# A change to a kernel

A Trainium2 kernel in raw Bass. Each change is traced through the code before it is run; then its result is given, and at the end why.

## The inputs

From the reference program:

~~~python
kernel_name = 'mk_cond_resid_d2_seqx_r2_36115d'
_drawn_inputs = setup_inputs
def setup_inputs(seed: int=0):
    np.random.seed(seed)
    _w = jnp.asarray
    def _rec_inputs():
        import jax
        import jax.numpy as jnp
        _rk = jax.random.key(seed)
        x = -7.109e-05 + 0.9999 * jax.random.normal(jax.random.fold_in(_rk, 1), (32, 128, 1024), jnp.float32)
        _lenS = 128 - jax.random.randint(jax.random.fold_in(_rk, 7), (32,), 0, max(1, 128 // 4) + 1, jnp.int32)
        _lenS2 = 128 - jax.random.randint(jax.random.fold_in(_rk, 8), (32,), 0, max(1, 128 // 4) + 1, jnp.int32)
        itok_B_1_198 = jax.random.randint(jax.random.fold_in(_rk, 11), (32,), 1, 199, jnp.int32)
        cond_1 = jax.random.uniform(jax.random.fold_in(_rk, 12), (32, 1), jnp.float32, 0.0, 1.37214)
        return (x, itok_B_1_198, cond_1)
    x, itok_B_1_198, cond_1 = _rec_inputs()
    def _L0_cond_setup():
        import jax, jax.numpy as jnp
        import numpy as np
        B, C, T = (128, 128, 1024)
        S, D = (200, 128)
        key = jax.random.key(seed)
        k1, k2, k3 = jax.random.split(key, 3)
        x = jax.random.normal(k1, (B, C, T), dtype=jnp.float32)
        conditions = jax.random.randint(k2, (B,), 0, S, dtype=jnp.int64)
        weights = jax.random.normal(k3, (S, C, D), dtype=jnp.float32) / jnp.sqrt(jnp.float32(C))
        return {'x': x, 'conditions': conditions, 'weights': weights}
    _L0_cond_all = _L0_cond_setup()
    _L0_cond_in = {k: v for k, v in _L0_cond_all.items() if k in ('weights',)}
    del _L0_cond_all
    def _L1_cond_setup():
        import jax, jax.numpy as jnp
        import numpy as np
        B, S, D_MODEL, NHEAD = (4, 1024, 1024, 16)
        HEAD_DIM = D_MODEL // NHEAD
        key = jax.random.key(seed)
        ks = jax.random.split(key, 6)
        scale = 1.0 / np.sqrt(D_MODEL)
        return {'hidden_states': jax.random.normal(ks[0], (B, S, D_MODEL), dtype=jnp.float32), 'attention_precision': jax.random.uniform(ks[1], (B, 1, 1), dtype=jnp.float32, minval=0.5, maxval=2.0), 'Wq': jax.random.normal(ks[2], (D_MODEL, D_MODEL), dtype=jnp.float32) * scale, 'Wk': jax.random.normal(ks[3], (D_MODEL, D_MODEL), dtype=jnp.float32) * scale, 'Wv': jax.random.normal(ks[4], (D_MODEL, D_MODEL), dtype=jnp.float32) * scale, 'Wo': jax.random.normal(ks[5], (D_MODEL, D_MODEL), dtype=jnp.float32) * scale}
    _L1_cond_all = _L1_cond_setup()
    _L1_cond_in = {k: v for k, v in _L1_cond_all.items() if k in ('Wq', 'Wk', 'Wv', 'Wo')}
    del _L1_cond_all
    return {'x': x, 'itok_B_1_198': itok_B_1_198, 'cond_1': cond_1, 'L0_cond_weights': _L0_cond_in['weights'], 'L1_cond_Wq': _L1_cond_in['Wq'], 'L1_cond_Wk': _L1_cond_in['Wk'], 'L1_cond_Wv': _L1_cond_in['Wv'], 'L1_cond_Wo': _L1_cond_in['Wo']}
def setup_inputs(seed=0):
    import zlib
    import numpy as np
    out = dict(_drawn_inputs(seed))
    spreads = {}
    factors = {}
    for name, (base, spread) in spreads.items():
        noise = np.random.default_rng([zlib.crc32(name.encode()), seed]).standard_normal(out[name].shape)
        drawn = base * np.exp(spread * noise) if base else spread * noise
        out[name] = jnp.asarray(drawn.astype(out[name].dtype))
    for name, factor in factors.items():
        out[name] = (out[name] * factor).astype(out[name].dtype)
    return out
~~~

## The kernel

This version passes the check below. Parts that the changes do not touch are left out, as marked.

~~~python
from contextlib import ExitStack
import numpy as np
import concourse.bass as bass
from concourse import mybir
B, S, D, H, HD = 32, 128, 1024, 16, 64
GB = 4
NG = B // GB
T = GB * S
DC = D // 128
NC = 4
NW = 200
NEG = -3.0e38
NGRP = 2 * NG
STEPS = 64
PAIR = 28
NP = B // 2
T_SEV = 64
T_ATT = T_SEV + PAIR * (NP - 2)
T_END = T_ATT + NGRP * STEPS
N_OUT = GB * 2
T_PAIR = T_END + N_OUT * DC
NPAIR = (NG - 1) * GB // 2
T_OUT = T_PAIR + NPAIR * PAIR
TICK = 4
T_START = -14
GROUP = (7, 0, 1, 2, 3, 4, 5, 6, 6, 7, 0, 1, 2, 3, 4, 5)
class At:
    def __init__(self):
        self.due = {}
    def put(self, t, item):
        self.due.setdefault(round(t * TICK), []).append(item)
    def __call__(self, tick):
        return self.due.get(tick, ())
def cond_attention(nc, x, idx, cond, w0, wq, wk, wv, wo, mask_d, ident_d, out):
    f32, f32r, i32 = mybir.dt.float32, mybir.dt.float32r, mybir.dt.int32
    ACT, ALU, AX = mybir.ActivationFunctionType, mybir.AluOpType, mybir.AxisListType.X
    pe, act, dve, pool, sp = nc.tensor, nc.scalar, nc.vector, nc.gpsimd, nc.sync
    x1_d = nc.dram_tensor("x1_scratch", [B, 128, D], f32).ap()
    xth_d = nc.dram_tensor("xth_scratch", [NG, 128, DC * T], f32).ap()
    xtl_d = nc.dram_tensor("xtl_scratch", [NG, 128, DC * T], f32).ap()
    vh_d = nc.dram_tensor("vh_scratch", [2, NG, 128, GB * 512], f32).ap()
    vl_d = nc.dram_tensor("vl_scratch", [2, NG, 128, GB * 512], f32).ap()
    wh_d = nc.dram_tensor("wh_scratch", [4, 128, DC * 512], f32).ap()
    wl_d = nc.dram_tensor("wl_scratch", [4, 128, DC * 512], f32).ap()
    at_d = nc.dram_tensor("at_scratch", [NG, 128, DC * T], f32).ap()
    woh_d = nc.dram_tensor("woh_scratch", [8, 128, 4 * 512], f32).ap()
    wol_d = nc.dram_tensor("wol_scratch", [8, 128, 4 * 512], f32).ap()
    with ExitStack() as ctx:
        def sb(name, shape, dt=f32, where=ctx):
            return where.enter_context(nc.sbuf_tensor("t_" + name, shape, dt))
        def pb(name):
            return ctx.enter_context(nc.psum_tensor("p_" + name, [128, 512], f32))
        def sem(name):
            return ctx.enter_context(nc.semaphore(name))
# ... lines 55 to 60 left out
        XH = [sb("XH0", [128, DC, T], f32r)]
        XL = [sb("XL0", [128, DC, T], f32r)]
        WSH, WSL = [None] * 7, [None] * 7
        def slot(n, where):
            WSH[n] = sb(f"WSH{n}", [128, 4, 512], f32r, where)
            WSL[n] = sb(f"WSL{n}", [128, 4, 512], f32r, where)
        with ExitStack() as early:
            for n in range(3):
                slot(n, early)
            with nc.sbuf_tensor("t_W0a", [128, DC, 512], f32) as tile:
                W0 = [tile]
            slot(3, early)
        WH, WL = [], []
# ... lines 74 to 76 left out
        with ExitStack() as early:
            slot(4, early)
            with nc.sbuf_tensor("t_W0b", [128, DC, 512], f32) as tile:
# ... lines 80 to 85 left out
        with nc.sbuf_tensor("t_Y1", [128, DC, 256], f32) as tile:
            Y1 = tile
        VH = [sb("VH0", [128, GB, 512], f32r)]
        with nc.sbuf_tensor("t_R1", [128, 2, D], f32) as tile:
            R1 = tile
        VL = [sb("VL0", [128, GB, 512], f32r)]
        with ExitStack() as early:
            SH = sb("SH", [128, 4, 512], f32r, early)
            SL = sb("SL", [128, 4, 512], f32r, early)
        with ExitStack() as early:
            BH = sb("BH", [128, 4, 512], f32r, early)
            BL = sb("BL", [128, 4, 512], f32r, early)
        VH.append(sb("VH1", [128, GB, 512], f32r))
        VL.append(sb("VL1", [128, GB, 512], f32r))
        with ExitStack() as early:
            XR = sb("XR", [128, DC, 256], f32, early)
            with nc.sbuf_tensor("t_TS1", [128, 4, 512], f32) as tile:
                TS = [None, tile]
            GA = sb("GA", [128, 3, 512], f32, early)
            SUM = sb("SUM", [128, 3, 512], f32, early)
            VOH = [sb(f"VOH{n}", [128, 512], f32r, early) for n in range(2)]
            VOL = [sb(f"VOL{n}", [128, 512], f32r, early) for n in range(2)]
            with nc.sbuf_tensor("t_TS0", [128, 4, 512], f32) as tile:
                TS[0] = tile
            VR = sb("VR", [128, 2, 512], f32, early)
            PR = sb("PR", [128, 512], f32, early)
            PRH = sb("PRH", [128, 512], f32r, early)
            PRL = sb("PRL", [128, 512], f32r, early)
            XT = [sb(f"XT{n}", [128, D], f32, early) for n in range(3)]
# ... lines 115 to 119 left out
        WEH = sb("WEH", [128, 4, 512], f32r)
        WEL = sb("WEL", [128, 4, 512], f32r)
        xr = [sb(f"xr{n}", [128, D]) for n in range(2)]
        PT = sb("PT", [128, GB, 256])
        PP = sb("PP", [128, GB, 2, 128])
        with nc.sbuf_tensor("t_LATE", [128, 4, 512], f32) as tile:
            LATE = tile
        KH = sb("KH", [128, GB, 256], f32r)
        KL = sb("KL", [128, GB, 256], f32r)
        QH = sb("QH", [128, T], f32r)
        QL = sb("QL", [128, T], f32r)
        PTH = sb("PTH", [128, GB, 256], f32r)
        PTL = sb("PTL", [128, GB, 256], f32r)
        AT = sb("AT", [128, 2, 2, 128])
        with nc.sbuf_tensor("t_WR", [128, 2, 512], f32) as tile:
            WR = tile
        OH = sb("OH", [128, 512], f32r)
        OL = sb("OL", [128, 512], f32r)
        PJ = [pb(f"PJ{n}") for n in range(3)]
        SC = [pb("SC0"), pb("SC1")]
        PV = [pb("PV0"), pb("PV1")]
        LP = pb("LP")
        pe_q, pe_k, pe_v, pe_o = sem("q_block"), sem("k_block"), sem("v_block"), sem("o_block")
        pe_sc, pe_pv = sem("scores"), sem("values")
        pe_a, pe_b = sem("l0_product"), sem("l0_turned")
# ... lines 145 to 147 left out
        act_v, dve_v = sem("v_high"), sem("v_low")
        pool_wi, act_wh, pool_wl = sem("l0_w_plus"), sem("l0_w_high"), sem("l0_w_low")
        act_xh, dve_xl, pool_xl, act_x1 = sem("l0_x_high"), sem("l0_x_low_dve"), sem("l0_x_low_pool"), sem("l0_x1")
        act_X, act_XR, dve_X, dve_XR = sem("x_high"), sem("x_raw"), sem("x_low"), sem("x_raw_rest")
        dve_T, act_T, dve_TL, l_T = sem("wv_sum"), sem("wv_sum_high"), sem("wv_sum_low"), [sem(f"load_wv{n}") for n in range(2)]
# ... lines 153 to 156 left out
        l_W = [sem(f"load_wq_wk{n}") for n in range(4)]
        l_W_rest = [sem(f"load_wk_rest{n}") for n in range(2)]
        l_W1 = sem("load_first_columns")
        act_Y, dve_Y = sem("y_high"), sem("y_low")
        dve_s, dve_m, act_e, dve_r = sem("masked"), sem("row_max"), sem("exp"), sem("row_recip")
        pool_n, dve_t = sem("normed"), sem("p_turned")
        act_pt, pool_pt, act_at = sem("pt_high"), sem("pt_low"), sem("at_out")
        dve_out = sem("out_row")
        dve_ix, dve_beta, pool_z = sem("index"), sem("beta"), sem("zeroed")
        l_ix, l_ident, l_mask, l_cond = sem("load_ix"), sem("load_ident"), sem("load_mask"), sem("load_cond")
        l_x = [sem(f"load_x{n}") for n in range(4)]
        l_w0 = [sem(f"load_w0_{n}") for n in range(4)]
        l_wv = [sem(f"load_wv_chunk{n}") for n in range(16)]
        l_XH = [sem(f"load_xh{n}") for n in range(2)]
        l_XL = [sem(f"load_xl{n}") for n in range(2)]
        l_V = [sem(f"load_v{n}") for n in range(2)]
        l_y = [sem(f"load_y{n}") for n in range(2)]
        l_x1 = [sem(f"load_x1_{n}") for n in range(4)]
        s_x1 = [sem(f"store_x1_{n}") for n in range(4)]
        s_xt = [sem(f"store_xt{n}") for n in range(2)]
        s_V = [sem(f"store_v{n}") for n in range(2)]
        s_at = [sem(f"store_at{n}") for n in range(2)]
        s_out = [sem(f"store_out{n}") for n in range(4)]
        l_rows = [sem(f"load_wo_rows{n}") for n in range(4)]
        pool_T = sem("wo_sum")
        act_O, dve_O, s_O = sem("wo_high"), sem("wo_low"), sem("store_wo")
        l_O = [sem(f"load_wo{n}") for n in range(8)]
        l_yp = [sem(f"load_pair{n}") for n in range(2)]
        l_xp = [sem(f"load_pair_x1_{n}") for n in range(2)]
        s_op = [sem(f"store_pair{n}") for n in range(2)]
        pool_S, act_A, dve_A = sem("pair_sum"), sem("pair_high"), sem("pair_low")
        pe_R, act_f, dve_c, pool_x = sem("product"), sem("first_product"), sem("gathered"), sem("x1_plus")
        step_at, sc_at, pv_at = At(), At(), At()
        mask_at, exp_at, recip_at, norm_at, turn0_at, turn1_at, half_at, ptl_at, at_at = (At() for _ in range(9))
        q_ev, ql_ev, kh_ev, kl_ev, vh_ev, vl_ev, v_store = (At() for _ in range(7))
        w_high, w_low = At(), At()
        l0_load, l0_w, l0_wi, l0_wh, l0_wl, l0_xh, l0_xl, l0_a, l0_x1, l0_b, l0_X, l0_XL = (At() for _ in range(12))
        X_store, X_load, V_load, y_load, y_high, y_low = (At() for _ in range(6))
        order, bank_of, before = [], {}, {}
        def block(kind, item):
            bank_of[kind, item] = len(order) % 3
            before[kind, item] = order[-3] if len(order) >= 3 else None
            order.append((kind, item))
        for n in range(2 * GB):
            block("v", n)
            for d in range(DC):
                step_at.put(8 * n + d, ("v", n, d))
            vh_ev.put(8 * n + 8, n)
            vl_ev.put(8 * n + 8.75, n)
            v_store.put(8 * n + 9.75, n)
        for d in range(DC):
            w_high.put((-8.5, -7.75, -6, -5, -0.5, 0.5, 1.5, 2.5)[d], d)
            w_low.put((-7.5, -6.5, -5, -4, 0.5, 1.5, 2.5, 3.5)[d], d)
            w_high.put(4 + 2.75 * d, 8 + d)
            w_low.put(4.75 + 2.75 * d, 8 + d)
        def plan_l0(bb, p, lead, gap=(3, 5)):
            if bb >= GB:
                l0_load.put(p - 12, bb)
                l0_w.put(p - 9, bb)
            l0_wi.put(p - 2, bb)
            l0_wh.put(p - 1, bb)
            l0_wl.put(p - 0.5, bb)
            for h in range(2):
                q = p + lead * h
                l0_xh.put(q - 0.25 if not h else q - 1, (bb, h))
                l0_xl.put(q, (bb, h))
                l0_a.put(q + gap[0], (bb, h))
                l0_x1.put(q + gap[0] + 0.75, (bb, h))
                l0_b.put(q + gap[1], (bb, h))
                l0_X.put(q + gap[1] + 0.75, (bb, h))
                l0_XL.put(q + gap[1] + (2.75 if bb >= GB and not h else 1.75), (bb, h))
        l0_wi.put(-8, 0)
        l0_wh.put(-6.5, 0)
        l0_wl.put(-6, 0)
        for h in range(2):
            l0_xh.put(-10 + h, (0, h))
            l0_xl.put(-9.5 + h, (0, h))
            l0_a.put(-5.5 + h, (0, h))
            l0_x1.put(-4 + h, (0, h))
            l0_b.put(-3 + h, (0, h))
            l0_X.put(-2 + 0.75 * h, (0, h))
            l0_XL.put(-1.5 + h, (0, h))
        for b in range(1, GB):
            plan_l0(b, 8 * b - 9, 1)
        plan_l0(GB, 41, 4, (4, 7))
        plan_l0(GB + 1, 48, 4, (4, 7))
        for p in range(3, NP):
            t = T_SEV + PAIR * (p - 2)
            plan_l0(2 * p, t - 34, 6, (4, 7))
            plan_l0(2 * p + 1, t - 21, 6, (4, 7))
        T_load, T_add, T_high, T_low = At(), At(), At(), At()
        Z_add, S_high, S_low, r_at, g_at, P_at = (At() for _ in range(6))
        for c in range(4):
            T_load.put((10, 13, 31, 50)[c], c)
            for i in range(4):
                t = (24, 33, 43, 59)[c] + i
                T_add.put(t, (c, i))
                T_high.put(t + 1, (c, i))
                T_low.put(t + 2, (c, i))
        for p in range(2, NP):
            t = T_SEV + PAIR * (p - 2)
            X_store.put(t - 4, p)
            for i in range(4):
                Z_add.put(t + (-5, -3.5, -2, 1)[i], (p, i))
                S_high.put(t + (-1.5, 0.5, 3, 6)[i], (p, i))
                S_low.put(t + (-0.5, 1.5, 4, 7)[i], (p, i))
            for i in range(7):
                P_at.put(t + 4 * i, (p, i))
            r_at.put(t + 4.25, p)
            for i, d in enumerate((8, 16, 20, 24, 28)):
                g_at.put(t + d + 0.25, (p, i))
            for i, d in enumerate((12, 21, 25, 29)):
                n = 2 * GB + 4 * (p - 2) + i
                vh_ev.put(t + d + 0.25, n)
                vl_ev.put(t + d + 1, n)
                v_store.put(t + d + 2, n)
        for p in range(2):
            X_store.put(27 + p, p)
        def quiet(cell):
            return T_ATT + 16 * cell + 21 + 9.5
        p_load, p_split, W_load = At(), At(), At()
        for m in range(16):
            p_load.put(72 + 21 * m, m)
            p_split.put(80 + 21 * m, m)
        for m in range(16, 32):
            p_load.put(quiet(1) - 22 + 11 * (m - 16) if m < 18 else quiet(m - 16) + 2.5, m)
            p_split.put(quiet(m - 14), m)
        for n, t in enumerate((T_ATT - 23.5, T_ATT - 15.5)):
            W_load.put(t, n)
        for j in range(NGRP):
            t0 = T_ATT + STEPS * j
            for c in range(NC):
                n = 4 * j + c
                for i, kind in enumerate("qk"):
                    block(kind, n)
                    for d in range(DC):
                        step_at.put(t0 + 16 * c + 8 * i + d, (kind, n, d))
                done = t0 + 16 * c + 8
                late = 2.5 if n else 0
                q_ev.put(done + late, n)
                ql_ev.put(done + late + 1, n)
                done += 8
                kh_ev.put(done + 0.25, n)
                kl_ev.put(done + 1, n)
                a = done + 5
                for u in range(GB):
                    k = u // 2
                    sc_at.put(a + k, GB * n + u)
                    mask_at.put(a + 1 + 2 * k, GB * n + u)
                    exp_at.put(a + (2, 3, 4, 5)[u], GB * n + u)
                turn0_at.put(a + 8, n)
                turn1_at.put(a + 13, n)
                for k in range(2):
                    P = 2 * n + k
                    recip_at.put(a + 4 + 2 * k, P)
                    norm_at.put(a + 4.25 + 2 * k, P)
                    half_at.put(a + 14 + k, P)
                    ptl_at.put(a + 15 + 2 * k, P)
                    v = a + 17 + k if n == 4 * NGRP - 1 else a + 18 + 2 * k
                    for z in range(2):
                        pv_at.put(v, 2 * P + z)
                    at_at.put(v + (0.75 if n == 4 * NGRP - 1 else 5.25), P)
            if j and j != NG:
                X_load.put(T_ATT + 1 if j == 1 else t0 - STEPS + (20 if j == NG + 1 else 1), j)
            V_load.put(t0 + 9 if j == 0 else t0 - STEPS + 28, j)
        t = T_ATT + STEPS * (NG - 1)
        W_load.put(t + 57, 2)
        W_load.put(t + 64.5, 3)
        W1_load = At()
        W1_load.put(t + 3, 0)
        for b in range(GB):
            t = T_END - STEPS + 2 + 12 * b
            y_load.put(t, b)
            y_high.put(t + 9.5, b)
            y_low.put(t + 11, b)
        turns = [(b, half) for half in (1, 0) for b in range(GB)]
        x1_load = At()
        for o in range(N_OUT):
            x1_load.put(T_END - 12 + 3 * o if o < 4 else T_END + 8 * o - 20, o)
        O_PLACE = (0, 1, 2, 3, 0, 1, 3, 2)
        O_load, O_add, O_split, O_fetch = At(), At(), At(), At()
        def O_cell(m):
            return quiet(19 + 5 * m // 4)
# ... lines 340 to 351 left out
        for q in range(NPAIR):
            t = T_PAIR + PAIR * q
            early = t - PAIR
            yp_load.put(T_END + (24, 34)[q] if q < 2 else t - PAIR - 8, q)
            xp_load.put(t + 5 if q == 0 else t - PAIR + 8, q)
            for i in range(4):
                S_add.put(early + (1, 3, 7, 12)[i], (q, i))
# ... lines 359 to 371 left out
        def four(tile):
            return tile.rearrange("p (k s) -> p k s", k=4)
        def x_slot(bb):
            return 3 if bb == 3 else bb % 3
        def x_tile(bb):
            if bb == 3:
                return XR[:, 0:4, :].rearrange("p d s -> p (d s)")
            return XT[x_slot(bb)][:]
        def x_uses(bb):
            return sum(x_slot(k) == x_slot(bb) for k in range(bb + 1))
        def x_prior(bb):
            return max((k for k in range(bb) if x_slot(k) == x_slot(bb)), default=None)
        def x1_stores(z):
            return sum(x_slot(k) == z for k in range(B))
        def x_cols(bb):
            return slice(bb % GB * 128, bb % GB * 128 + 128)
        opening_banks = [LP, PV[1], SC[1], PV[0], SC[0]]
        def l0_bank(bb, h):
            return opening_banks[(2 * bb + h) % 5] if bb < GB else (LP, PV[1])[h]
        def l0_bank_before(bb, h):
            i = 2 * bb + h
            if bb < GB:
                return i - 4 if i >= 5 else 0
            return 2 * GB if bb == GB else i - 1
        def wv_tile(wi):
            half, d = divmod(wi, DC)
            k, d = divmod(d, 4)
            high, low = ((WSH[(0, 2)[k]], WSL[(0, 2)[k]]) if half == 0 else (BH, BL) if k == 0 else (WSH[6], WSL[6]))
            return high[:, d, :], low[:, d, :]
        def raw_wv(c):
            return [TS[c == 1][:, n, :] for n in range(4)]
        T_PLACE = (0, 1, 3, 2)
        T_SLOT = (4, 3, 1, 5)
        def raw_x(p, b, k):
            return XR[:, 4 * k:4 * k + 4, b * 128:(b + 1) * 128]
        def x_sum(i):
            return (four(SUM[:, 0, :]), four(SUM[:, 1, :]), raw_x(0, 1, 0), four(SUM[:, 2, :]))[i]
        S_ORDER = (1, 2, 0, 3)
        def v_operand(p, i):
            if i in (0, 2, 5):
                k, b = {0: (0, 0), 2: (1, 0), 5: (1, 1)}[i]
                return tuple(t[:, 4 * k:4 * k + 4, x_cols(2 * p + b)] for t in (XH[0], XL[0]))
            s = S_ORDER[{1: 0, 3: 1, 4: 2, 6: 3}[i]]
            return four(SH[:, s, :]), four(SL[:, s, :])
        def v_bank(p, i):
            which = (0, 1, 0, 1, 2, 1, 2)[i]
            return (SC[0], SC[1], PV[0])[which] if p % 2 else PJ[which]
        def v_piece(n):
            if n < 2 * GB:
                return n % GB, n // GB
            p, i = divmod(n - 2 * GB, 4)
            b, half = ((0, 0), (1, 1), (1, 0), (0, 1))[i]
            return 2 * (p + 2) + b, half
        def v_raw(n):
            if n < 2 * GB:
                return PJ[bank_of["v", n]][:]
            p, i = divmod(n - 2 * GB, 4)
            if i == 0:
                return v_bank(p + 2, 0)[:]
            return VR[:, i % 2, :]
        def x_at_(j):
            return j % 2 if j < NG else (j + 1) % 2
        OPERAND = (0, 4, 1, 5, 3, 2, 6)
        def batches(q):
            b0 = GB * GROUP[NG + 1 + q // 2] + 2 * (q % 2)
            return b0, b0 + 1
        def operand(q, i):
            if q % 2:
                halves = XH[1][:, i, :], XL[1][:, i, :]
            elif i < 4:
                halves = VH[1][:, i, :], VL[1][:, i, :]
            elif i < 6:
                halves = tuple(t[:, 2 * (i - 4):2 * (i - 4) + 2, :].rearrange("p u s -> p (u s)") for t in (PTH, PTL))
            else:
                halves = QH[:], QL[:]
            return tuple(four(h) for h in halves)
        def w_sum(i):
            return wo_tile((0, 6, 2, 5, 4, 7, 3)[i])
        def p_bank(q, i):
            which = (0, 1, 0, 1, 2, 1, 2)[i]
            return PJ[which] if q % 2 else (LP, SC[0], SC[1])[which]
        def y_half(q, k):
            if q % 2:
                return Y1[:, 4 * k:4 * k + 4, :].rearrange("p d (b s) -> p d b s", b=2)
            return (PP[:].rearrange("p u h k -> p (u h k)"), PT[:].rearrange("p u k -> p (u k)"))[k].rearrange("p (d b s) -> p d b s", d=4, b=2)
        def sums(i):
            return (WR[:, 0, :], WR[:, 1, :], None, AT[:].rearrange("p k u s -> p (k u s)"))[i].rearrange("p (d s) -> p d s", d=4)
        def raw_operand(q, i):
            if i < 3:
                b, k = ((0, 0), (0, 1), (1, 1))[i]
                return y_half(q, k)[:, :, b, :]
            if i == 5:
                return y_half(q, 0)[:, :, 1, :]
            return sums(i - 3)
        def x1_half(q, b, half):
            tile = R1[:, b, :] if q % 2 else xr[b][:]
            return tile[:, half * 512:(half + 1) * 512]
        def out_tile(o):
            return xr[o // 2 % 2][:, 512 * (o % 2):512 * (o % 2) + 512]
        def wo_rows(place):
            return xr[place // 2][:, 512 * (place % 2):512 * (place % 2) + 512]
        def wo_tile(k):
            tiles, half = {0: ((WH[0], WL[0]), 0), 1: ((VH[0], VL[0]), 0), 2: ((WH[0], WL[0]), 1), 3: ((WEH, WEL), 0),
                           4: ((WH[1], WL[1]), 0), 5: ((XH[0], XL[0]), 0), 6: ((WH[1], WL[1]), 1), 7: ((XH[0], XL[0]), 1)}[k]
            return tuple(t[:, 4 * half:4 * half + 4, :] for t in tiles)
        def qk_piece(m):
            if m < 16:
                return PR[:], PRH[:], PRL[:]
            return xr[m % 2][:, 0:512], OH[:], OL[:]
        def y_piece(y):
            return xr[y % 2][:].rearrange("p (d s) -> p d s", d=DC)
        def loads_of(j):
            return sum(x_at_(k) == x_at_(j) for k in range(1, j + 1) if k != NG)
# ... lines 485 to 497 left out
        def three(bank, lh, ll, rh, rl, first, last, goes_on=False):
            pe.matmul(bank, lh, rh, start=first, stop=False, skip_group_check=goes_on)
            pe.matmul(bank, lh, rl, start=False, stop=False, skip_group_check=goes_on)
            return pe.matmul(bank, ll, rh, start=False, stop=last, skip_group_check=goes_on)
# ... lines 502 to 549 left out
                mm.then_inc(pe_k, 1)
        def pe_v_product(p, i):
            k = p - 2
            bank = v_bank(p, i)
            lh, ll = v_operand(p, i)
            if i in (0, 2, 5):
                pe.wait_ge(dve_X, 4 * p + {0: 1, 2: 2, 5: 4}[i])
            else:
                pe.wait_ge(dve_S, 4 * k + {1: 1, 3: 2, 4: 3, 6: 4}[i])
            if i == 0:
                pe.wait_ge(dve_v, 7 if k == 0 else 8 if k == 1 else 8 + 4 * (k - 2) + 1)
            elif i == 1:
                if k < 2:
                    pe.wait_ge(dve_v, 8)
                else:
                    pe.wait_ge(dve_g, 5 * (k - 2) + 5)
            elif i == 2:
                pe.wait_ge(act_r, k + 1)
            elif i in (3, 5, 6):
                pe.wait_ge(dve_g, 5 * k + {3: 1, 5: 2, 6: 3}[i])
            if k == 0 and i in (1, 3, 4, 5):
                pe.wait_ge(dve_TL, 16)
            for d in range(4):
                mm = three(bank[:], lh[:, d], ll[:, d], WSH[i][:, d, :], WSL[i][:, d, :], i in (0, 1, 4) and d == 0, d == 3, i in (2, 3, 5, 6))
            mm.then_inc(pe_P, 1)
        def pe_scores(U):
            n, u = divmod(U, GB)
            cols = slice(u * 128, (u + 1) * 128)
            if u == 0:
                pe.wait_ge(dve_k, 2 * n + 2)
            if U == 0:
                pe.wait_ge(dve_v, 64)
            z = u // 2
            three(SC[z][:, 256 * (u % 2):256 * (u % 2) + 256], QH[:, cols], QL[:, cols], KH[:, u, :], KL[:, u, :], True, True).then_inc(pe_sc, 1)
        def pe_values(U):
            n, u, z = U // GB, U % GB, U % 2
            j, c = divmod(n, NC)
            k = u // 2
            cc = slice(c * 128, (c + 1) * 128)
            if z == 0:
                pe.wait_ge(pool_pt, U // 2 + 1)
                if c == 0 and u == 0:
                    pe.wait_ge(l_V[j % 2], 32 * (j // 2 + 1))
                if n:
                    pe.wait_ge(act_at, 2 * n + k - 1)
            to = PV[k][:, z * 256:z * 256 + 256]
            three(to, VH[j % 2][:, u, cc], VL[j % 2][:, u, cc], PTH[:, u, :], PTL[:, u, :], True, True).then_inc(pe_pv, 1)
        def pe_l0_a(bb, h):
            bank = l0_bank(bb, h)
            if bb < GB:
                pe.wait_ge(pool_wl, bb + 1)
                pe.wait_ge(dve_xl, 2 * bb + h + 1)
                if l0_bank_before(bb, h):
                    pe.wait_ge(dve_X, l0_bank_before(bb, h))
            else:
                pe.wait_ge(pool_xl, 2 * (bb - GB) + h + 1)
                pe.wait_ge(dve_X, l0_bank_before(bb, h))
                if bb > GB and h == 1:
                    pe.wait_ge(dve_XR, bb - GB)
            three(bank[:], wh[:], wl[:], xh[h][:], xl[h][:], True, True).then_inc(pe_a, 1)
        def pe_l0_b(bb, h):
            bank = l0_bank(bb, h)
            pe.wait_ge(act_x1, 2 * bb + h + 1)
            if bb == 0 and h == 0:
                pe.wait_ge(l_ident, 16)
            for k in range(4):
                tt = h * 4 + k
                mm = pe.transpose(bank[:, k * 128:(k + 1) * 128], x_tile(bb)[:, tt * 128:(tt + 1) * 128], ident[:])
            mm.then_inc(pe_b, 1)
        def pe_out_step(tick):
            if tick < T_END * TICK or tick >= T_PAIR * TICK or tick % TICK:
                return
            o, d = divmod(tick // TICK - T_END, DC)
            b, half = turns[o]
            if d == 0:
                pe_wait_bank("o", o)
                pe.wait_ge(dve_Y, b + 1)
            quarter = ((0, 2), (1, 3))[half][d // 4]
            if b == 0 and d % 4 == 0:
                pe.wait_ge(l_O[quarter], 32)
            cols = slice(b * 128, (b + 1) * 128)
            rh, rl = wo_tile(quarter)
            mm = three(PJ[bank_of["o", o]][:], XH[1][:, d, cols], XL[1][:, d, cols], rh[:, d % 4, :], rl[:, d % 4, :], d == 0, d == DC - 1)
            if d == DC - 1:
                mm.then_inc(pe_o, 1)
        def pe_product(q, i):
            bank = p_bank(q, i)
            lh, ll = operand(q, OPERAND[i])
            rh, rl = w_sum(i)
            pe.wait_ge(dve_A, 7 * q + OPERAND[i] + 1)
            if i in (2, 3, 5, 6):
                if i == 2:
                    pe.wait_ge(act_f, q + 1)
                else:
                    pe.wait_ge(dve_c, 6 * q + {3: 1, 5: 3, 6: 4}[i])
            elif q >= 2:
                pe.wait_ge(dve_c, 6 * (q - 2) + 6)
            elif q == 1:
                pe.wait_ge(dve_out, N_OUT)
            if q == 0 and i in (1, 3, 4, 5):
                pe.wait_ge(l_O[{1: 6, 3: 5, 4: 4, 5: 7}[i]], 32)
            for d in range(4):
                mm = three(bank[:], lh[:, d], ll[:, d], rh[:, d], rl[:, d], i in (0, 1, 4) and d == 0, d == 3, i in (2, 3, 5, 6))
            mm.then_inc(pe_R, 1)
        def pe_zeros(n):
            pe.wait_ge(pool_z, 1)
            for _ in range(n):
                pe.matmul(PJ[2][:], PRL[:, 0:128], PRL[:], start=True, stop=True)
        def pe_program():
            pe_zeros(18)
            for tick in range(T_START * TICK, (T_OUT + 4) * TICK):
# ... lines 661 to 665 left out
                for q, i in R_at(tick):
                    pe_product(q, i)
                for bb, h in l0_a(tick):
                    pe_l0_a(bb, h)
                for bb, h in l0_b(tick):
                    pe_l0_b(bb, h)
                for U in sc_at(tick):
# ... lines 673 to 675 left out
        def act_x_halves(bb, h):
            act.wait_ge(l_x[x_slot(bb)], 16 * x_uses(bb))
            if bb:
                act.wait_ge(pe_a, 2 * bb + h - 1)
            act.activation(xh[h][:], x_tile(bb)[:, h * 512:(h + 1) * 512], ACT.Copy).then_inc(act_xh, 1)
# ... lines 681 to 700 left out
        def act_sum_high(p, i):
            k, s = p - 2, S_ORDER[i]
            act.wait_ge(pool_Z, 4 * k + s + 1)
            if k == 0:
                act.wait_ge(pe_v, 8)
            else:
                act.wait_ge(pe_P, 7 * (k - 1) + (1, 3, 4, 6)[i] + 1)
            act.activation(four(SH[:, s, :]), x_sum(s), ACT.Copy).then_inc(act_S, 1)
        def act_v_high(n):
            if n < 2 * GB:
                act.wait_ge(pe_v, n + 1)
            else:
                k, i = divmod(n - 2 * GB, 4)
                if i == 0:
                    act.wait_ge(pe_P, 7 * k + 3)
                else:
                    act.wait_ge(dve_g, 5 * k + (3, 4, 5)[i - 1])
            if n >= 2:
                act.wait_ge(s_V[n % 2], 32 * (n // 2))
            act.activation(VOH[n % 2][:], v_raw(n), ACT.Copy).then_inc(act_v, 1)
        def act_program():
            for tick in range(T_START * TICK, (T_OUT + 4) * TICK):
                for bb in l0_wh(tick):
                    act.wait_ge(pool_wi, bb + 1)
                    if bb:
                        act.wait_ge(pe_a, 2 * bb)
                    act.activation(wh[:], wr[bb % 4][:], ACT.Copy).then_inc(act_wh, 1)
                for bb, h in l0_xh(tick):
                    act_x_halves(bb, h)
                for bb, h in l0_x1(tick):
                    act.wait_ge(pe_a, 2 * bb + h + 1)
                    act.activation(x_tile(bb)[:, h * 512:(h + 1) * 512], l0_bank(bb, h)[:], ACT.Copy).then_inc(act_x1, 1)
                for p in r_at(tick):
# ... lines 734 to 739 left out
                    act.activation(GA[:, 0, :], v_bank(p, 0)[:], ACT.Copy).then_inc(act_r, 1)
                for bb, h in l0_X(tick):
                    act_X_half(bb, h)
                for p, i in S_high(tick):
                    act_sum_high(p, i)
                for n in vh_ev(tick):
# ... lines 746 to 749 left out
                for c, i in T_high(tick):
                    act.wait_ge(dve_T, 4 * c + i + 1)
                    act.wait_ge(dve_w, 16)
                    act.activation(WSH[T_SLOT[i]][:, c, :], raw_wv(c)[T_PLACE[i]], ACT.Copy).then_inc(act_T, 1)
                for m in p_split(tick):
                    raw, high, low = qk_piece(m)
                    act.wait_ge(l_p[m % 2], 16 * (m // 2 + 1))
# ... lines 757 to 885 left out
        def dve_program():
# ... lines 887 to 892 left out
            for tick in range(T_START * TICK, (T_OUT + 4) * TICK):
                if tick == 8 * TICK:
                    dve.wait_ge(l_cond, 16)
                    dve.tensor_scalar(beta[:], beta[:], 4.0, HD ** -0.5, ALU.min, ALU.mult).then_inc(dve_beta, 1)
                for bb, h in l0_xl(tick):
                    if bb >= GB:
                        continue
                    dve.wait_ge(act_xh, 2 * bb + h + 1)
                    dve.tensor_tensor(xl[h][:], x_tile(bb)[:, h * 512:(h + 1) * 512], xh[h][:].bitcast(f32), ALU.subtract).then_inc(dve_xl, 1)
                for p, i in g_at(tick):
                    dve_gather(p, i)
                for bb, h in l0_XL(tick):
                    dve_X_half(bb, h)
                for p, i in S_low(tick):
                    s = S_ORDER[i]
                    dve.wait_ge(act_S, 4 * (p - 2) + i + 1)
# ... lines 909 to 924 left out
                for c, i in T_low(tick):
                    dve.wait_ge(act_T, 4 * c + i + 1)
                    high, low = WSH[T_SLOT[i]][:, c, :], WSL[T_SLOT[i]][:, c, :]
                    dve.tensor_tensor(low, raw_wv(c)[T_PLACE[i]], high.bitcast(f32), ALU.subtract).then_inc(dve_TL, 1)
                for m in p_split(tick - TICK):
                    raw, high, low = qk_piece(m)
                    dve.wait_ge(act_p, m + 1)
# ... lines 932 to 1023 left out
        def pool_program():
            pool.memset(PRL[:].bitcast(f32), 0.0).then_inc(pool_z, 1)
            for tick in range(T_START * TICK, (T_OUT + 4) * TICK):
# ... lines 1027 to 1033 left out
                if tick == (T_ATT + 10) * TICK:
                    pool.wait_ge(s_V[0], 32 * 32)
                    pool.wait_ge(s_V[1], 32 * 32)
                    pool.memset(PT[:], 0.0).then_inc(pool_z, 1)
                for bb in l0_wi(tick):
                    pool.wait_ge(l_w0[bb % 4], 16 * (bb // 4 + 1))
                    if bb == 0:
                        pool.wait_ge(l_ident, 16)
                    pool.tensor_tensor(wr[bb % 4][:], wr[bb % 4][:], ident[:], ALU.add).then_inc(pool_wi, 1)
                for bb in l0_wl(tick):
                    pool.wait_ge(act_wh, bb + 1)
                    pool.tensor_tensor(wl[:], wr[bb % 4][:], wh[:].bitcast(f32), ALU.subtract).then_inc(pool_wl, 1)
                for bb, h in l0_xl(tick):
                    if bb < GB:
                        continue
                    pool.wait_ge(act_xh, 2 * bb + h + 1)
                    pool.tensor_tensor(xl[h][:], x_tile(bb)[:, h * 512:(h + 1) * 512], xh[h][:].bitcast(f32), ALU.subtract).then_inc(pool_xl, 1)
                for p, i in Z_add(tick):
                    pool_x_sum(p, i)
                for P in norm_at(tick):
# ... lines 1054 to 1095 left out
        def sp_load_x(bb):
            old = x_prior(bb)
            if old is not None:
                sp.wait_ge(pe_b, 2 * old + 2)
                sp.wait_ge(s_x1[x_slot(bb)], 16 * (x_uses(bb) - 1))
            sp.dma_start(x_tile(bb), x[bb]).then_inc(l_x[x_slot(bb)], 16)
        def sp_load_w0(bb):
            z = bb % 4
            if bb == 0:
                sp.wait_ge(dve_ix, 3)
            if bb >= 4:
                sp.wait_ge(pool_wl, bb - 3)
            r = sp.value_load(ix2[0:1, bb:bb + 1], min_val=0, max_val=NW - 1)
            sp.dma_start(wr[z][:], w0[bass.ds(r, 1), :, :].rearrange("o c d -> (o c) d")).then_inc(l_w0[z], 16)
        def sp_load_wv(wi):
            half, d = divmod(wi, DC)
            sp.dma_start(W0[half][:, d, :], wv[d * 128:(d + 1) * 128, half * 512:(half + 1) * 512]).then_inc(l_wv[wi], 16)
        def sp_load_sums(c):
            if c >= 2:
                sp.wait_ge(dve_TL, (4, 12)[c - 2])
            for place in range(4):
                r0, c0 = 512 * (place // 2) + 128 * c, 512 * (place % 2)
                sp.dma_start(raw_wv(c)[place], wv[r0:r0 + 128, c0:c0 + 512]).then_inc(l_T[c == 1], 16)
        def sp_store_X(p):
            g, cols = p // 2, slice(256 * (p % 2), 256 * (p % 2) + 256)
            sp.wait_ge(dve_X, 4 * p + 4)
            for tile, to in ((XH[0], xth_d), (XL[0], xtl_d)):
                sp.dma_start(to[g].rearrange("p (d t) -> p d t", d=DC)[:, :, cols], tile[:, :, cols].bitcast(f32)).then_inc(s_xt[p % 2], 16)
        def sp_store_v(n):
            bb, half = v_piece(n)
            g, b = divmod(bb, GB)
            cols = slice(b * 512, (b + 1) * 512)
            sp.wait_ge(dve_v, n + 1)
            sp.dma_start(vh_d[half][g][:, cols], VOH[n % 2][:].bitcast(f32)).then_inc(s_V[n % 2], 16)
            sp.dma_start(vl_d[half][g][:, cols], VOL[n % 2][:].bitcast(f32)).then_inc(s_V[n % 2], 16)
        def sp_load_qk(m):
# ... lines 1132 to 1137 left out
            elif m == 16:
                sp.wait_ge(dve_S, 4 * (NP - 2))
                sp.wait_ge(s_V[0], 32 * 32)
                sp.wait_ge(s_V[1], 32 * 32)
# ... lines 1142 to 1144 left out
        def sp_store_qk(m):
            cols = slice(m % 8 * 512, m % 8 * 512 + 512)
            raw, high, low = qk_piece(m)
            sp.wait_ge(act_p, m + 1)
            sp.dma_start(wh_d[m // 8][:, cols], high.bitcast(f32)).then_inc(s_p, 16)
            sp.wait_ge(dve_p, m + 1)
            sp.dma_start(wl_d[m // 8][:, cols], low.bitcast(f32)).then_inc(s_p, 16)
        def qk_half(n, low, cols):
            return (wh_d, wl_d)[low][n].rearrange("p (d e) -> p d e", d=DC)[:, :, cols]
        def sp_load_W(n):
            tiles = WH[n % 2], WL[n % 2]
            for part in range(1 if n % 2 == 0 else 2):
                cols = slice(0, 512) if n % 2 == 0 else slice(256 * part, 256 * part + 256)
                for low in range(2):
                    if n < 2 and part == 0:
                        if n == 0 and low == 0:
                            sp.wait_ge(s_p, 32 * 16)
                        sp.wait_ge(pe_P, 7 * (NP - 3) + 2 * n + low + 1)
                    elif n == 2 and low == 0:
                        sp.wait_ge(pe_q, 4 * NG)
# ... lines 1165 to 1167 left out
        def sp_load_W1():
            sp.wait_ge(s_p, 32 * 32)
            sp.wait_ge(pe_k, 4 * (NG - 1))
            for n in range(2):
                for low in range(2):
                    to = (XH[0], XL[0])[low][:, :, 128 * n:128 * n + 128].bitcast(f32)
                    sp.dma_start(to, qk_half(2 + n, low, slice(0, 128))).then_inc(l_W1, 16)
        def sp_load_X(j):
            z, g = x_at_(j), GROUP[j]
            if j == 1:
                sp.wait_ge(pe_P, 7 * (NP - 2))
                for n in range(2):
                    sp.wait_ge(s_xt[n], 32 * NG)
            elif j == NG + 1:
                sp.wait_ge(pe_k, 4 * NG + 1)
            else:
                sp.wait_ge(pe_k, 4 * (j - 1))
            sp.dma_start(XH[z][:].bitcast(f32).rearrange("p d t -> p (d t)"), xth_d[g]).then_inc(l_XH[z], 16)
            sp.dma_start(XL[z][:].bitcast(f32).rearrange("p d t -> p (d t)"), xtl_d[g]).then_inc(l_XL[z], 16)
        def sp_load_V(j):
            ph, g = j // NG, GROUP[j]
            if j == 0:
                sp.wait_ge(pe_P, 7 * (NP - 2))
                sp.wait_ge(s_V[0], 32 * 32)
                sp.wait_ge(s_V[1], 32 * 32)
            elif j >= 2:
                sp.wait_ge(pe_pv, 16 * (j - 1))
            for tile, src in ((VH[j % 2], vh_d), (VL[j % 2], vl_d)):
                sp.dma_start(tile[:].bitcast(f32).rearrange("p u e -> p (u e)"), src[ph][g]).then_inc(l_V[j % 2], 16)
        def sp_load_x1(o):
            b, half = turns[o]
            if o < 4:
                sp.wait_ge(dve_Y, GB)
                for z in range(3):
                    sp.wait_ge(s_x1[z], 16 * x1_stores(z))
            else:
                sp.wait_ge(s_out[o % 4], 16)
            sp.dma_start(out_tile(o), x1_d[GROUP[NG] * GB + b][:, half * 512:(half + 1) * 512]).then_inc(l_x1[o % 4], 16)
        def sp_load_y(y):
            if y == 0:
                sp.wait_ge(dve_O, 32)
                sp.wait_ge(s_at[0], 16 * NC * (NG + 1))
                sp.wait_ge(s_at[1], 16 * NC * (NG + 1))
            elif y >= 2:
                sp.wait_ge(dve_Y, y - 1)
            src = at_d[GROUP[NG]].rearrange("p (d t) -> p d t", d=DC)[:, :, y * 128:(y + 1) * 128]
            sp.dma_start(xr[y % 2][:].rearrange("p (d s) -> p d s", d=DC), src).then_inc(l_y[y % 2], 16)
        def sp_load_wo_rows(c, place):
            if c == 0 and place == 0:
                sp.wait_ge(dve_p, 32)
            elif c:
                sp.wait_ge(dve_O, 8 * (c - 1) + (5, 6, 8, 7)[place])
                if place in (0, 3):
                    sp.wait_ge(pool_T, 4 * (c - 1) + (3 if place == 0 else 4))
            r0, c0 = 512 * (place // 2) + 128 * c, 512 * (place % 2)
            sp.dma_start(wo_rows(place), wo[r0:r0 + 128, c0:c0 + 512]).then_inc(l_rows[place], 16)
        def sp_store_wo(c, k):
            m, cols = 8 * c + k, slice(c * 512, (c + 1) * 512)
            sp.wait_ge(act_O, m + 1)
            sp.dma_start(woh_d[k][:, cols], OH[:].bitcast(f32)).then_inc(s_O, 16)
            sp.wait_ge(dve_O, m + 1)
            sp.dma_start(wol_d[k][:, cols], OL[:].bitcast(f32)).then_inc(s_O, 16)
        def sp_load_wo(k, low):
            if k == 3 and not low:
                sp.wait_ge(s_O, 32 * 32)
            if k == 1:
                sp.wait_ge(pe_pv, 16 * (NGRP - 1))
            elif k in (0, 2):
                sp.wait_ge(pe_q, 64)
            elif k != 3:
                sp.wait_ge(pe_k, 64)
            sp.dma_start(wo_tile(k)[low].bitcast(f32).rearrange("p d e -> p (d e)"), (woh_d, wol_d)[low][k]).then_inc(l_O[k], 16)
# ... lines 1240 to 1254 left out
        def sp_load_pair_x1(q):
            if q == 0:
                for n in range(4):
                    sp.wait_ge(s_out[n], 16 * 2)
            elif q == 1:
                sp.wait_ge(pe_o, GB)
            else:
                sp.wait_ge(s_op[q % 2], 64 * (q // 2))
            for k, bb in enumerate(batches(q)):
                tile = R1[:, k, :] if q % 2 else xr[k][:]
                sp.dma_start(tile, x1_d[bb]).then_inc(l_xp[q % 2], 16)
        def sp_program():
# ... lines 1267 to 1284 left out
            for tick in range(T_START * TICK, (T_OUT + 4) * TICK):
                if tick == 0:
                    sp.dma_start(mask[:], mask_d).then_inc(l_mask, 16)
                    sp.dma_start(beta[:], cond.to_broadcast([128, B])).then_inc(l_cond, 16)
                for bb in l0_load(tick):
                    sp_load_x(bb)
                for bb in l0_w(tick):
                    sp_load_w0(bb)
                for c in T_load(tick):
                    sp_load_sums(c)
                for bb, h in l0_x1(tick):
                    if h == 1:
                        sp.wait_ge(act_x1, 2 * bb + 2)
# ... lines 1298 to 1300 left out
                for p in X_store(tick):
                    sp_store_X(p)
                for m in p_load(tick):
                    sp_load_qk(m)
                for m in p_split(tick - TICK):
                    sp_store_qk(m)
                for n in W_load(tick):
# ... lines 1308 to 1354 left out
_OUT = ((B, S, D), "float32")
def kernel(x, itok_B_1_198, cond_1, L0_cond_weights, L1_cond_Wq, L1_cond_Wk, L1_cond_Wv, L1_cond_Wo):
# ... lines 1357 to 1373 left out
    args = [nc.dram_tensor(n, a.shape, mybir.dt.from_np(a.dtype), kind="ExternalInput").ap() for n, a in arrays.items()]
    out = nc.dram_tensor("out", _OUT[0], mybir.dt.from_np(np.dtype(_OUT[1])), kind="ExternalOutput").ap()
# ... lines 1376 to 1379 left out
~~~

## The check

Each version is built for the chip and then run in the instruction-level simulator with its race detector on. The run must end, and the outputs must be finite and agree with the reference within bounds. A version can fail by a data race, a semaphore race, a deadlock, NaN or inf, wrong values, a read of memory that it has not written, or a refusal by the build. The simulator fills memory that was never written with NaN and refuses most reads of bytes that still belong to an earlier tile. The race detector takes semaphore waits and drains, with what follows from them, as order. Queue order serves between TensorE's matmuls and transposes, except in the row-tile case below; on another engine it does not order a compute instruction's write after an earlier compute instruction's read, whatever the distance. It also counts as data races, when nothing orders them, two engines on one PSUM bank and 32-partition quadrant, reads included; two matmuls from different row tiles of one tiling mode into one bank and quadrant; and two Pool instructions in which different Q7 cores both read or both write the same 16 partitions, the cores being counted from each operand's start partition. A wait on an engine's compute instruction covers its earlier compute instructions. Most reads of SBUF or PSUM bytes last written under another tensor's name are refused, padding included.

## Change 1, to the kernel above

~~~diff
--- before.py
+++ after.py
@@ -209,22 +209,34 @@
             w_low.put((-7.5, -6.5, -5, -4, 0.5, 1.5, 2.5, 3.5)[d], d)
             w_high.put(4 + 2.75 * d, 8 + d)
             w_low.put(4.75 + 2.75 * d, 8 + d)
-        def plan_l0(bb, p, lead, gap=(3, 5)):
-            if bb >= GB:
-                l0_load.put(p - 12, bb)
-                l0_w.put(p - 9, bb)
+        def plan_l0(bb, p):
             l0_wi.put(p - 2, bb)
             l0_wh.put(p - 1, bb)
             l0_wl.put(p - 0.5, bb)
             for h in range(2):
-                q = p + lead * h
+                q = p + h
                 l0_xh.put(q - 0.25 if not h else q - 1, (bb, h))
                 l0_xl.put(q, (bb, h))
-                l0_a.put(q + gap[0], (bb, h))
-                l0_x1.put(q + gap[0] + 0.75, (bb, h))
-                l0_b.put(q + gap[1], (bb, h))
-                l0_X.put(q + gap[1] + 0.75, (bb, h))
-                l0_XL.put(q + gap[1] + (2.75 if bb >= GB and not h else 1.75), (bb, h))
+                l0_a.put(q + 3, (bb, h))
+                l0_x1.put(q + 3.75, (bb, h))
+                l0_b.put(q + 5, (bb, h))
+                l0_X.put(q + 5.75, (bb, h))
+                l0_XL.put(q + 6.75, (bb, h))
+        def plan_l0_pair(bb, p):
+            l0_load.put(p - 18, bb)
+            l0_w.put(p - 21, bb)
+            l0_wi.put(p - 13, bb)
+            l0_wh.put(p - 9.75, bb)
+            l0_wl.put(p - 9, bb)
+            for h in range(2):
+                q = p + 3 * h
+                l0_xh.put(p + (-12, -9.5)[h], (bb, h))
+                l0_xl.put(p + (-11, -8.5)[h], (bb, h))
+                l0_a.put(q, (bb, h))
+                l0_x1.put(q + 0.75, (bb, h))
+                l0_b.put(q + 5, (bb, h))
+                l0_X.put(q + 5.75, (bb, h))
+                l0_XL.put(q + (7.5, 6.75)[h], (bb, h))
         l0_wi.put(-8, 0)
         l0_wh.put(-6.5, 0)
         l0_wl.put(-6, 0)
@@ -237,13 +249,11 @@
             l0_X.put(-2 + 0.75 * h, (0, h))
             l0_XL.put(-1.5 + h, (0, h))
         for b in range(1, GB):
-            plan_l0(b, 8 * b - 9, 1)
-        plan_l0(GB, 41, 4, (4, 7))
-        plan_l0(GB + 1, 48, 4, (4, 7))
-        for p in range(3, NP):
+            plan_l0(b, 8 * b - 9)
+        for p in range(2, NP):
             t = T_SEV + PAIR * (p - 2)
-            plan_l0(2 * p, t - 34, 6, (4, 7))
-            plan_l0(2 * p + 1, t - 21, 6, (4, 7))
+            plan_l0_pair(2 * p, t - 30)
+            plan_l0_pair(2 * p + 1, t - 16)
         T_load, T_add, T_high, T_low = At(), At(), At(), At()
         Z_add, S_high, S_low, r_at, g_at, P_at = (At() for _ in range(6))
         for c in range(4):
@@ -257,9 +267,9 @@
             t = T_SEV + PAIR * (p - 2)
             X_store.put(t - 4, p)
             for i in range(4):
-                Z_add.put(t + (-5, -3.5, -2, 1)[i], (p, i))
-                S_high.put(t + (-1.5, 0.5, 3, 6)[i], (p, i))
-                S_low.put(t + (-0.5, 1.5, 4, 7)[i], (p, i))
+                Z_add.put(t + (-4.5, -3, -1.25, 0.25)[i], (p, i))
+                S_high.put(t + (-1.25, 2.5, 5.25, 7.5)[i], (p, i))
+                S_low.put(t + (-0.25, 3.5, 6.25, 9)[i], (p, i))
             for i in range(7):
                 P_at.put(t + 4 * i, (p, i))
             r_at.put(t + 4.25, p)
@@ -276,8 +286,9 @@
             return T_ATT + 16 * cell + 21 + 9.5
         p_load, p_split, W_load = At(), At(), At()
         for m in range(16):
-            p_load.put(72 + 21 * m, m)
-            p_split.put(80 + 21 * m, m)
+            t = T_SEV + PAIR * (2 + m // 2) + (9.75, 23.25)[m % 2]
+            p_load.put(t - 9, m)
+            p_split.put(t, m)
         for m in range(16, 32):
             p_load.put(quiet(1) - 22 + 11 * (m - 16) if m < 18 else quiet(m - 16) + 2.5, m)
             p_split.put(quiet(m - 14), m)
@@ -602,6 +613,8 @@
                 if l0_bank_before(bb, h):
                     pe.wait_ge(dve_X, l0_bank_before(bb, h))
             else:
+                if h == 0:
+                    pe.wait_ge(pool_wl, bb + 1)
                 pe.wait_ge(pool_xl, 2 * (bb - GB) + h + 1)
                 pe.wait_ge(dve_X, l0_bank_before(bb, h))
                 if bb > GB and h == 1:
~~~

### Trace

1. Hunks, in order.
   - `plan_l0` loses its lead and gap and now serves batches 1 to 3 only.
   - `plan_l0_pair` is new and serves batches 4 to 31. It moves the loads (XT, wr, l_x, l_w0), wi/wh/wl, xh/xl, the first product, x1, the turn, X and XL.
   - The calls start at t-30 for the even batch and t-16 for the odd one. Pair 2 now uses 34 and 48.
   - `Z_add`, `S_high` and `S_low` get new times (SUM, XR, SH, SL).
   - Pieces m<16 of the wq/wk split move (PR, PRH, PRL, l_p, s_p).
   - `pe_l0_a` gains `pe.wait_ge(pool_wl, bb + 1)` for h==0 on batches past the opening.
   - No tile, bank or DRAM range changes. Each engine's issue order does.

2. Opening batches. With the old defaults, lead 1 and gap (3, 5) gave a at q+3, x1 at q+3.75, b at q+5, X at q+5.75 and XL at q+6.75 for bb<GB. The new constants are the same, so the opening is unchanged.

3. Is `wl` ready for the product? Pool now issues xl(bb,0) at p-11, wl at p-9 and xl(bb,1) at p-8.5. A wait on `pool_xl` for h=0 therefore no longer covers wl. The added wait for bb+1 covers it, and h=1 is later on PE and also waits for an xl behind wl. Value for bb=4: pool_wl 5, incremented at 25, against the product at 34. For bb=31: 32 at 403, product at 412.

4. Reuse of wh, wl and wr.
   - ACT writes wh after `pe.a` count 2*bb, i.e. both products of bb-1. That PE work waited for pool_wl of bb-1, so Pool's read of wh is covered too.
   - Pool writes wl after act_wh bb+1, behind the same PE count.
   - wr[z] is reloaded after pool_wl bb-3, the last use of batch bb-4. ACT's read precedes it through act_wh. This closes.

5. Reuse of xh and xl. ACT overwrites xh[h] after pe_a 2*bb+h-1. For (5,0) that is 9, the product (4,0) at 34, with the copy at 36. For (5,1) it is 10, the product at 37, with the copy at 38.5. The PE product waited on pool_xl (dve_xl for batch 3), so the subtraction's read of xh is behind it as well. Pool's xl write follows act_xh. No race is left.

6. The x tile. `sp_load_x` waits for pe_b 2*old+2 and the slot's s_x1. Batch 4 loads at 16 into slot 1, held by batch 1, whose turn ends at 5. Batch 7 loads at 58 and batch 4's last turn is at 42. In steady state the load is at p-18 and the turn of bb-3 at p-34. The in-place x1 write follows pe_a, which followed the half's xl read.

7. Banks LP and PV[1]: xh(bb) at p-12 now precedes ACT's X(bb-1,0) at p-8.25. In the old order, from batch 6 on, xh(bb,0) came after it, so pool_xl also covered ACT's reads of LP. Is PE's overwrite still ordered? It waits dve_X 2*bb-1 for h=0 and 2*bb for h=1, plus dve_XR bb-GB. DVE reads that bank too, and ACT and DVE reads of one bank must be ordered in the passing version, so dve_X should stand behind ACT's reads. The deciding lines of `act_X_half` and `dve_X_half` are left out. Batch 4 waits for 8, the whole opening. The printed lines show no gap.

8. XH[0] columns, earliest case. X(4,0) writes columns 0:128 at 39.75, where it was 48.75. Those columns are last read by v item 4, steps 32 to 39. The turn (4,0) is also in tick 39, and in the printed part of `pe_program` l0_b comes late in the tick; the place of the step call is in left-out lines. Any explicit pe_v wait of 5 or 6 is reachable, since items 4 and 5 need nothing from X(4,0). X(5,0) at 53.75 follows item 5, which ended at 47. The X_store(0) at 27 is long issued; its s_xt wait is unseen.

9. Deadlock on the in-order queues, one middle pair with t as its product start. Batch 2p+2 has start t-2, batch 2p+3 has t+12.
   - PE: P0 at t, a1 t+1, b0 t+3, P1 t+4, b1 t+6, P2 t+8, P3 and a0 t+12, a1 t+15, P4 t+16, b0 t+17, P5 and b1 t+20, P6 t+24, then a0 of the next at t+26.
   - ACT: S_high t-1.25, 2.5, 5.25, 7.5; X t+3.75, 6.75; xh of the odd batch t and t+2.5, its wh t+2.25, which waits for pe_a at t+1.
   - DVE: S_low t-0.25, 3.5, 6.25, 9; XL t+5.5, 7.75, then t+19.5, 21.75.
   - a0 at t+12 needs dve_X from t+5.5, a1 needs t+7.75. P1, P3, P4 and P6 need dve_S from t-0.25, 3.5, 6.25 and 9. Every printed wait points backward in time.

10. Sums and XR. Z runs at t-4.5, -3, -1.25, 0.25, after XL(2p+1,1) at t-6.25. S_high i=0 uses s=1 and waits for two Z, done at t-3; i=1 uses s=2, three Z, done at t-1.25. Sum 2 sits in XR columns of b=1. The next write there is X(2p+3,0) at t+17.75, whose turn at t+17 is behind P3 on PE, which waited dve_S 4k+2. Columns of b=0 are rewritten at t+3.75, after the last Z at t+0.25. The old gap was also after Z (t+1 to t+1.75), and pool_xl (t-6 then) did not cover it, so another wait must, likely an explicit one in the left-out lines. It stays reachable.

11. SUM[0] shares bytes with TS1 by the allocation order. TS1's last T_low is at 38 on DVE. Z(2,0) is at 59.5, and XL(5,1) on DVE is at 57.75, after it. TS0 lies under VR, PR and PRH and ends at T_low 64. The first PR load moves from 72 to 120.75, the safer direction.

12. The split. m=0: load 120.75, split 129.75, low and store 130.75. m=1: load 134.25, split 143.25. m=2: load 148.75. m=15: split 339.25. Each load comes after the previous store in SP's order, and indices and counts are unchanged. W_load 0 at 432.5 waits s_p 512, posted by then. `sp_load_qk` is partly left out.

13. SP early order: w(4) 13, x(4) 16, w(5) 27, x(5) 30, T_load 31 on dve_TL 4 (29), w(6) 41, x(6) 44, T_load 50 on dve_TL 12 (48). Nothing waits on a later SP item.

14. Forecast: a pass. The riskiest new access is the first product's read of wl after xl(bb,0) moved ahead of it, closed by `pe.wait_ge(pool_wl, bb + 1)`. The remaining doubt is an order that only the old ACT sequence gave in the left-out X-half code.

Verdict before the run: it passes the check (chance of passing: 84 in 100).

### Result

The version passed the check.

## Why change 1 passed

A near version failed with a data race:

~~~text
RaceCondition: Single-core race (core 0)
READ(t_wh) without proper synchronization with prior op WRITE(t_wh) which is Activation instruction #49, but this READ is only synchronized with Activation instructions through #46.
Prior Instruction I-7172 : ACT Activation wait:S[l0_product]>=8 out=[dt.float32r@t_wh_set:[[128, 128], [1, 128]]] in=[dt.float32@t_wr0_set:[[128, 128], [1, 128]], 0, 1, 0] func=ActivationFunctionType.Copy  update:S[l0_w_high]++1
[cut]
~~~

From that version to this one:

~~~diff
--- before.py
+++ after.py
@@ -614,4 +614,6 @@
                     pe.wait_ge(dve_X, l0_bank_before(bb, h))
             else:
+                if h == 0:
+                    pe.wait_ge(pool_wl, bb + 1)
                 pe.wait_ge(pool_xl, 2 * (bb - GB) + h + 1)
                 pe.wait_ge(dve_X, l0_bank_before(bb, h))
~~~

The fragile place is the first product of each later batch, which reads `wh` and `wl`. Before the change, `plan_l0` put `l0_wl` at p-0.5 and the first `l0_xl` at p. Pool therefore issued the wl subtraction first, and the PE wait on `pool_xl` covered it and, through `act_wh`, ACT's write of `wh`.

`plan_l0_pair` puts the first `l0_xl` at p-11 and `l0_wl` at p-9, so that wait now reaches only an earlier Pool instruction. The added `pe.wait_ge(pool_wl, bb + 1)` at h==0 restores the order. For h==1, PE is already past that wait, and xl(bb,1) at p-8.5 also stands behind wl.

The near version lacks exactly these two lines. Its message names an ACT write of `t_wh` from `t_wr0_set` waiting for `l0_product` 8. By the code that is batch 4: 2*bb is 8 and 4 % 4 is 0. The message does not name the reader; it is likely the product (4,0), synchronized only through ACT #46 while the write is #49. The deciding rule, from the check and the message, is that order here must come from semaphore waits and drains and what follows from them; a wait on a compute instruction covers it, that engine's earlier compute instructions and what these had waited for, but not a later one.

On a chip. No chip run of this version is shown, and a pass in the simulator leaves that open.

The trace in hindsight. The forecast was right. Step 3 decided it: for batch 4 the xl subtraction is at 23, wl at 25 and the product at 34, with `pool_wl` 5 awaited. The near run confirms the missing order for `wh`; `wl` had the same gap by the code, though no message names it.

Step 7 (ACT's reads of the bank behind `dve_X`) and step 10 (an explicit wait before XR columns are rewritten) rested on left-out lines, as did the `pe_v` wait in step 8 and parts of `sp_load_qk` in step 12. The pass settles those doubts for the simulator only; which unseen line gives each order stays unknown.

To carry over. When a software-pipeline change reorders two producers on one engine, check every consumer that waited only on the later one's semaphore: that wait no longer covers the producer now issued after it, nor what that producer had waited for.
